# A change to a kernel

A Trainium2 kernel in raw Bass. Each change is traced through the code before it is run; then its result is given, and at the end why.

## The inputs

From the reference program:

~~~python
kernel_name = 'mk_hybrid_d2_jaxref_r8_af8f7c'
~~~

The reference program's inputs, by name, type and shape:

~~~text
L0_attn_a_x: float32 [4, 1024, 128]
L0_attn_a_W_in: float32 [512, 128]
L0_attn_a_conv_w: float32 [256, 4]
L0_attn_a_conv_b: float32 [256]
L0_attn_a_W_xproj: float32 [33, 256]
L0_attn_a_A_log: float32 [16]
L0_attn_a_D_param: float32 [256]
L0_attn_a_W_out: float32 [128, 256]
L0_attn_b_qkv_weight: float32 [384, 128]
L0_attn_b_proj_weight: float32 [128, 128]
L0_attn_b_proj_bias: float32 [128]
L0_ffn_router_W: float32 [128, 15]
L0_ffn_router_b: float32 [15]
L0_ffn_sW1: float32 [128, 128]
L0_ffn_sb1: float32 [128]
L0_ffn_sW2: float32 [128, 128]
L0_ffn_sb2: float32 [128]
L0_ffn_eW1: float32 [15, 128, 128]
L0_ffn_eb1: float32 [15, 128]
L0_ffn_eW2: float32 [15, 128, 128]
L0_ffn_eb2: float32 [15, 128]
L1_attn_a_Wq: float32 [128, 128]
L1_attn_a_Wk: float32 [128, 128]
L1_attn_a_Wv: float32 [128, 128]
L1_attn_a_Wbeta: float32 [64, 128]
L1_attn_a_bbeta: float32 [64]
L1_attn_a_Wmix: float32 [64, 128]
L1_attn_a_bmix: float32 [64]
L1_attn_a_Wout: float32 [128, 128]
L1_attn_a_bout: float32 [128]
L1_attn_a_ln_g: float32 [128]
L1_attn_a_ln_b: float32 [128]
L1_attn_b_W_qkv: float32 [384, 128]
L1_attn_b_b_qkv: float32 [384]
L1_attn_b_W_o: float32 [128, 128]
L1_attn_b_b_o: float32 [128]
L1_ffn_router_W: float32 [128, 15]
L1_ffn_router_b: float32 [15]
L1_ffn_sW1: float32 [128, 128]
L1_ffn_sb1: float32 [128]
L1_ffn_sW2: float32 [128, 128]
L1_ffn_sb2: float32 [128]
L1_ffn_eW1: float32 [15, 128, 128]
L1_ffn_eb1: float32 [15, 128]
L1_ffn_eW2: float32 [15, 128, 128]
L1_ffn_eb2: float32 [15, 128]
~~~

## The kernel

This version passes the check below. Parts that the changes do not touch are left out, as marked.

~~~python
from contextlib import ExitStack
import numpy as np
import concourse.bass as bass
from concourse import mybir
P = 128
BATCH, SEQ = 4, 1024
TILES = BATCH * SEQ // P
TPB = SEQ // P
GT = 4
BLK = GT * P
BLOCKS = TILES // GT
LN_EPS = 1e-5
# ... lines 13 to 20 left out
    def __init__(self, eng, sem, base=0):
        self.eng, self.sem, self.base, self.n = eng, sem, base, 0
# ... lines 23 to 37 left out
def shape_constants():
    ident = np.eye(P, dtype=np.float32)
# ... lines 40 to 80 left out
def select_parts():
    sel = np.zeros((P, 2, 2, P), np.float32)
    for c in range(P):
        head, d = c % 32 // 8, c % 8
        for i, parts in enumerate(((0, 1, 0), (0, 0, 1))):
# ... lines 86 to 88 left out
class Prenorm:
    def __init__(self, nc, ctx, const, x, name, xt_ps, parities=2):
        self.nc, self.const, self.x = nc, const, x
        def sb(n, shape):
            return ctx.enter_context(nc.sbuf_tensor(f"{name}_{n}", shape, F32))
        def sem(n):
            return nc.alloc_semaphore(f"{name}_{n}")
# ... lines 96 to 99 left out
        self.xn = sb("xn", [P, GT, P])
        self.xt = sb("xt", [P, parities, BLK])
        self.xt_ps = xt_ps
        self.stat_link, self.stats_ready = sem("stat_link"), sem("stats_ready")
        self.rstd_ready, self.xn_ready = sem("rstd_ready"), sem("xn_ready")
# ... lines 105 to 108 left out
    def moments(self, dve, q, tile=None):
        tile = tile or (lambda j: q * GT + j)
        dve.wait_ge(self.xn_ready, q)
# ... lines 112 to 124 left out
    def invert(self, pool, q):
        pool.wait_ge(self.stats_ready, q + 1)
        self.nc.gpsimd.tensor_tensor(self.rstd[:, :], self.mv[:, :, 1], self.const["minus_half"][:, 0:GT],
                                     ALU.pow).then_inc(self.rstd_ready, 1)
    def scale(self, dve, q, tile=None, xn_used=None, xn_free=None):
# ... lines 130 to 137 left out
        ins.then_inc(self.xn_ready, 1)
    def transpose(self, pe, q):
        pe.wait_ge(self.xn_ready, q + 1)
        pe.wait_ge(self.xt_ready, q)
        for j in range(GT):
            ins = pe.transpose(self.xt_ps[:, j, :], self.xn[:, j, :], self.const["ident"][:, :])
        ins.then_inc(self.xt_ps_ready, 1)
    def copy(self, act, q, p, xt_used=None):
        act.wait_ge(self.xt_ps_ready, q + 1)
        if xt_used is not None:
            act.wait_ge(*xt_used)
        self.nc.scalar.copy(self.xt[:, p, :], self.xt_ps[:, :, :]).then_inc(self.xt_ready, 1)
NS = 16
SW = 32
DI = 2 * P
HALVES = 2
CONV = 4
CHUNK = 32
CHUNKS = P // CHUNK
# ... lines 157 to 166 left out
        def sem(n):
            return nc.alloc_semaphore(f"{name}_{n}")
# ... lines 169 to 176 left out
def mamba_scan(nc, x, const, w, loads, name, y, gate, xc, flag, coef_dram):
    with ExitStack() as ctx:
        def sb(n, shape, dt=F32):
            return ctx.enter_context(nc.sbuf_tensor(f"{name}_{n}", shape, dt))
        def sem(n):
            return nc.alloc_semaphore(f"{name}_{n}")
# ... lines 183 to 190 left out
        norm = Prenorm(nc, ctx, const, x, name + "_n", parities=1, xt_ps=tr_ps)
# ... lines 192 to 213 left out
        sel = sb("sel", [P, 2 * CHUNKS])
# ... lines 215 to 274 left out
        def _(pe):
            pe.wait_ge(*all_of(*weights_first))
            pe.wait_ge(init_done, 1)
            def tokens(a, tr_free):
                pe.wait_ge(norm.xn_ready, a + 1)
# ... lines 280 to 358 left out
        def _(act):
# ... lines 360 to 365 left out
            def project(a):
                norm.copy(act, a, 0)
                for i in range(HALVES):
                    act.wait_ge(ring_ready, RING * a + i + 1)
                    act.wait_ge(halo_done, a)
                    nc.scalar.copy(xp[:, i, :, CONV - 1:], ring_ps[:, i, :, :]).then_inc(ring_used, 1)
# ... lines 372 to 381 left out
            def decays(a):
# ... lines 383 to 390 left out
                nc.scalar.activation(sel[:, :], small_ps[:, SEL:SEL + 2 * CHUNKS], ACT.Exp).then_inc(exps_done, 1)
# ... lines 392 to 394 left out
            def by_token(a):
                for i in range(HALVES):
                    act.wait_ge(ring_ready, RING * a + 4 + i + 1)
                    nc.scalar.copy(xtok[:, :, P * i:P * (i + 1)], ring_ps[:, i, :, :]).then_inc(ring_used, 1)
# ... lines 399 to 427 left out
        def _(dve):
# ... lines 429 to 446 left out
            def gates(a):
                for i in range(HALVES):
                    dve.wait_ge(tz_done, HALVES * a + i + 1)
                    nc.vector.scalar_tensor_tensor(gate[:, i, :, slice(a * P, (a + 1) * P)], tz[:, i, :, :], 1.0,
                                                   ring_ps[:, i, :, :], ALU.add, ALU.mult).then_inc(ring_used, 1)
# ... lines 452 to 498 left out
            def scan(tt, more):
                chain = Chain(dve, link_sem, 1 + STEPS * tt)
                link = chain.link
                now = slice(tt * P, (tt + 1) * P)
# ... lines 503 to 520 left out
                nc.vector.tensor_copy(bounds[:, :, now], tr_ps[:, 2:4, :]).then_inc(tr_used, 1)
# ... lines 522 to 534 left out
                for k in range(CHUNKS):
# ... lines 536 to 538 left out
                    nc.vector.scalar_tensor_tensor(h[:, k, :], h[:, (k - 1) % CHUNKS, :], sel[:, k:k + 1], u_ps[:, k, :],
                                                   ALU.mult, ALU.add).then_inc(h_ready, 1)
# ... lines 541 to 577 left out
def mamba_steps(nc, name, y, xc, flag, coef_dram):
    with ExitStack() as ctx:
# ... lines 580 to 588 left out
        def _(sp):
            failed = sp.value_load(flag[0:1, 0:1], min_val=0, max_val=1)
            with sp.If(failed > 0):
                with sp.Fori(0, PIECES) as n:
                    sp.wait_ge(rows_used, n)
                    src = coef_dram[bass.ds(n * STEP_ROWS, STEP_ROWS), :]
                    sp.dma_start(rows[:, :, :, :, :].rearrange("p t k b s -> p t (k b s)"),
                                 src.unsqueeze(0).to_broadcast([P, STEP_ROWS, 3 * BATCH * NS])).then_inc(rows_loaded, 16)
        @block.vector
        def _(dve):
            failed = dve.value_load(flag[0:1, 0:1], min_val=0, max_val=1)
            with dve.If(failed > 0):
# ... lines 601 to 603 left out
                with dve.Fori(0, PIECES) as n:
                    dve.wait_ge(rows_loaded, 16 * (n + 1))
                    chain = Chain(dve, step_link, 1 + n * (OPS * STEP_ROWS))
                    for r in range(STEP_ROWS):
# ... lines 608 to 610 left out
                        xt = xc[:, :, :, bass.ds(t, 1)].to_broadcast([P, HALVES, BATCH, NS])
# ... lines 612 to 621 left out
def mamba_output(nc, x, const, w, name, y, gate, xc):
    with ExitStack() as ctx:
        OUT_BANKS = 4
        o_ps = Banks(const["psum"]).take(OUT_BANKS, GT, P)
# ... lines 626 to 631 left out
        def _(dve):
# ... lines 633 to 645 left out
            def add(q):
                dve.wait_ge(o_ready, q + 1)
                xq = x[:, q * GT:(q + 1) * GT, :]
                nc.vector.tensor_tensor(xq, o_ps[:, q % OUT_BANKS, :, :], xq, ALU.add).then_inc(added, 1)
# ... lines 650 to 672 left out
def ffn_stage(nc, x, const, w, loaded, name, out=None, fetch=None):
    with ExitStack() as ctx:
        def sb(n, shape, dt=F32):
            return ctx.enter_context(nc.sbuf_tensor(f"{name}_{n}", shape, dt))
        def sem(n):
            return nc.alloc_semaphore(f"{name}_{n}")
# ... lines 679 to 681 left out
        norm = Prenorm(nc, ctx, const, x, name + "_n", xt_ps=banks.take(GT, P))
# ... lines 683 to 722 left out
        def _(pool):
# ... lines 724 to 739 left out
            pool.wait_ge(norm.xn_ready, 1)
# ... lines 741 to 811 left out
        def _(act):
            act.wait_ge(loaded[0], loaded[1])
            def copy_x(q, p):
                act.wait_ge(norm.xt_ps_ready, q + 1)
                nc.scalar.copy(xt_parts[:, p, 0, :], norm.xt_ps[:, :, :]).then_inc(xt_high, 1)
# ... lines 817 to 820 left out
            def relu(g, e):
                act.wait_ge(h_ready, NE * g + e + 1)
                act.wait_ge(y_ready, NE * g + e)
                nc.scalar.activation(h[:, e % H_RING, :], h_ps[:, e % 2, :], ACT.Relu,
                                     bias=w["b1"][:, e:e + 1]).then_inc(relu_done, 1)
            def copy_cwt(q, p):
                act.wait_ge(cwt_ps_ready, q + 1)
                nc.scalar.copy(cwt[:, p, :], cwt_ps[0:B2_ROWS, :, :]).then_inc(cwt_ready, 1)
# ... lines 829 to 840 left out
            for some in (slice(0, W1_PIECES[1]), slice(W1_PIECES[1], NE)):
                nc.scalar.copy(w1_parts[:, 0, some, :], w["w1"][:, some, :]).then_inc(w1_high, 1)
            nc.scalar.copy(b2_parts[:, :], w["b2"][:, :]).then_inc(b2_high, 1)
# ... lines 844 to 849 left out
        def _(dve):
            STEPS = 1 + 3 + 3
            def shift(q):
                chain = Chain(dve, dve_link, STEPS * q)
                dve.wait_ge(logit_ready, q + 1)
                nc.vector.tensor_tensor(prob[:, :, 0:E], logit_ps[:, :, 0:E],
                                        w["router_b"][:, :].unsqueeze(1).to_broadcast([P, GT, E]),
                                        ALU.add).then_inc(logit_used, 1)
# ... lines 858 to 925 left out
BPB = BLOCKS // BATCH
def linear_attention_stage(nc, x, const, w, loaded, name):
    with ExitStack() as ctx:
        def sb(n, shape, dt=F32):
            return ctx.enter_context(nc.sbuf_tensor(f"{name}_{n}", shape, dt))
        def sem(n):
            return nc.alloc_semaphore(f"{name}_{n}")
        banks = Banks(const["psum"])
        norm = Prenorm(nc, ctx, const, x, name + "_n", xt_ps=banks.take(GT, P))
# ... lines 935 to 948 left out
        heads_ready, bias_added = sem("heads_ready"), sem("bias_added")
# ... lines 950 to 954 left out
        def _(pool):
            pool.wait_ge(*loaded)
            def bias(q):
                pool.wait_ge(norm.xn_ready, q + 1)
                tiles = x[:, q * GT:(q + 1) * GT, :]
                nc.gpsimd.tensor_tensor(tiles, tiles, w["proj_row"][:, :].unsqueeze(1).to_broadcast([P, GT, P]),
                                        ALU.add).then_inc(bias_added, 1)
# ... lines 962 to 967 left out
        def _(pe):
            pe.wait_ge(*loaded)
            def project_in(q):
# ... lines 971 to 978 left out
                pe.matmul(q_ps[:, :], w["q"][:, :], norm.xt[:, p, :], start=True, stop=True).then_inc(q_ready, 1)
# ... lines 980 to 988 left out
            def ratio_parts(q):
                pe.wait_ge(heads_ready, q // BPB + 1)
# ... lines 991 to 1033 left out
        def _(act):
# ... lines 1035 to 1037 left out
            def features(q):
# ... lines 1039 to 1046 left out
                nc.scalar.activation(qt[:, q % BPB, :], q_ps[:, :], ACT.Relu).then_inc(qt_ready, 1)
            def copy_ratio(q):
# ... lines 1049 to 1051 left out
                nc.scalar.copy(rt[:, :], y_ps[:, :, :]).then_inc(rt_ready, 1)
# ... lines 1053 to 1067 left out
        def _(dve):
# ... lines 1069 to 1072 left out
            def heads(b):
                dve.wait_ge(vk_added, BPB * (b + 1))
                if b:
                    dve.wait_ge(nd_ready, BPB * b)
# ... lines 1077 to 1092 left out
            def add(q):
                dve.wait_ge(y_ready, q + 1)
                dve.wait_ge(bias_added, q + 1)
                xq = x[:, q * GT:(q + 1) * GT, :]
                nc.vector.tensor_tensor(xq, y_ps[:, :, :], xq, ALU.add).then_inc(x_done, 1)
# ... lines 1098 to 1132 left out
def retention_stage(nc, x, const, w, loaded, name, fetch=None):
    with ExitStack() as ctx:
        def sb(n, shape, dt=F32):
            return ctx.enter_context(nc.sbuf_tensor(f"{name}_{n}", shape, dt))
        def sem(n):
            return nc.alloc_semaphore(f"{name}_{n}")
        banks = Banks(const["psum"])
        y_ps = banks.take(GT, P)
        norm = Prenorm(nc, ctx, const, x, name + "_n", xt_ps=y_ps)
# ... lines 1142 to 1149 left out
        shift = sb("shift", [P, GT])
# ... lines 1151 to 1190 left out
        def _(pool):
            pool.wait_ge(*loaded)
            def invert(q):
                norm.invert(pool, q)
                pool.wait_ge(norm.rstd_ready, q + 1)
                nc.gpsimd.tensor_tensor(shift[:, :], norm.mv[:, :, 0], norm.rstd[:, :], ALU.mult).then_inc(shift_ready, 1)
# ... lines 1197 to 1202 left out
            def keep(a):
                pool.wait_ge(norm.xn_ready, a + 1)
# ... lines 1205 to 1210 left out
                nc.gpsimd.tensor_tensor(x[:, tiles, :], x[:, tiles, :], w["ln_b"][:, :].unsqueeze(1).to_broadcast(row),
                                        ALU.add).then_inc(res_ready, 1)
# ... lines 1213 to 1323 left out
        def _(act):
            act.wait_ge(*loaded)
            act.wait_ge(weights_ready, 3)
            def scale(q):
# ... lines 1328 to 1334 left out
                ins.then_inc(norm.xn_ready, 1)
            def decays(a):
                for i in range(DECAYS):
# ... lines 1338 to 1340 left out
                    nc.scalar.activation(th[:, i, :], ring_ps[:, (PAIRS * a + DECAY) % 2, i, :], ACT.Tanh,
                                         bias=half_b[:, i:i + 1], scale=0.5).then_inc(tanh_done, 1)
# ... lines 1343 to 1367 left out
            def copy_num(q, m):
# ... lines 1369 to 1372 left out
                nc.scalar.copy(num[:, m, :], num_ps[:, m, :]).then_inc(num_copied, 1)
            def copy_den(q):
# ... lines 1375 to 1377 left out
                nc.scalar.activation(rd[:, :, :], den_ps, ACT.Identity, bias=eps[:, :]).then_inc(den_copied, 1)
# ... lines 1379 to 1411 left out
        def _(dve):
# ... lines 1413 to 1421 left out
            def rope(a):
                now = slice(a % 2 * BLK, (a % 2 + 1) * BLK)
# ... lines 1424 to 1430 left out
            def features(a):
# ... lines 1432 to 1436 left out
                nc.vector.scalar_tensor_tensor(phi[:, p, :, :], rot[:, :, :], 0.0, ex[:, :, :], ALU.max, ALU.add)\
                    .then_inc(phi_ready, 1)
                dve.wait_ge(phi_ready, a + 1)
                for i, pair in enumerate(VALUES):
                    dve.wait_ge(ring_ready, len(JOBS) * a + 2 * pair + 2)
                    nc.vector.tensor_tensor(kv[:, p, 2 * i:2 * i + 2, :], ring_ps[:, (PAIRS * a + pair) % 2, :, :],
                                            phi[:, p, 1, :].unsqueeze(1).to_broadcast([P, 2, BLK]), ALU.mult)\
                        .then_inc(ring_used, 1)
            def scans(q, m):
# ... lines 1446 to 1450 left out
                for s in range(STATES):
                    ins = nc.vector.tensor_tensor_scan(
                        state[:, m, s, :], beta[:, p, m, :], phi[:, p, 1, :] if s == 0 else kv[:, p, s - 1, :],
                        state[:, m, s, BLK - 1:BLK] if p else 0.0, ALU.mult, ALU.add)
# ... lines 1455 to 1459 left out
                nc.vector.tensor_tensor(prod[:, 1:STATES, :], state[:, m, 1:STATES, :],
                                        phi[:, p, 0, :].unsqueeze(1).to_broadcast([P, HD4, BLK]), ALU.mult)\
                    .then_inc(num_prod, 1)
            def invert(q):
                dve.wait_ge(den_copied, q + 1)
                nc.vector.reciprocal(rd[:, :, :], rd[:, :, :]).then_inc(inverted, 1)
                dve.wait_ge(inverted, q + 1)
                dve.wait_ge(mix_ready, q + 1)
                nc.vector.tensor_tensor(rd[:, :, :], rd[:, :, :], mix[:, q % 2, :, :], ALU.mult).then_inc(rd_ready, 1)
# ... lines 1469 to 1473 left out
            def add_residual(q):
# ... lines 1475 to 1478 left out
                nc.vector.tensor_tensor(z[:, :, :], y_ps[:, :, :], res[:, q % KEPT, :, :], ALU.add).then_inc(z_ready, 1)
# ... lines 1480 to 1491 left out
            def finish(q):
                dve.wait_ge(zn_ready, q + 1)
                nc.vector.tensor_tensor(zn[:, :, :], zn[:, :, :], w["ln_g"][:, :].unsqueeze(1).to_broadcast([P, GT, P]),
# ... lines 1495 to 1497 left out
                nc.vector.tensor_tensor(xq, xq, zn[:, :, :], ALU.add).then_inc(x_done, 1)
# ... lines 1499 to 1502 left out
            for i in range(BLOCKS):
# ... lines 1504 to 1516 left out
                    finish(i - 1)
                invert(i)
            divide(BLOCKS - 1)
            add_residual(BLOCKS - 1)
            finish(BLOCKS - 1)
HEADS, HD = 16, 8
HT = 4
UNITS = BATCH * HT
PROBS = 4
VW = 32
KTS = ((0, 4), (1, 8))
E_STEPS = 2 * sum(n for _, n in KTS)
PV_STEPS = E_STEPS // 2
PV_LAG = 4
def exp_steps():
    return [(qb, kt, pair, kt == 0, kt == n - 1) for qb, n in KTS for kt in range(n) for pair in range(HT // 2)]
def max_jobs():
    jobs = []
    for i in range(TPB):
        for half in range(1 + i // GT):
            width = min(BLK, (i + 1) * P - half * BLK)
            heads = BLK // width
# ... lines 1539 to 1554 stand in the diff
        at = [[] for _ in range(E_STEPS)]
# ... lines 1556 to 1572 stand in the diff
            q = BPB * (b + 1)
            if t == 1:
                put((2, ("stat", q)), (6, ("xt", q)), (8, ("qk", q, 0)), (10, ("qk", q, 1)), (12, ("stat", q + 1)),
                    (16, ("v", q)), (17, ("xt", q + 1)), (19, ("qk", q + 1, 0)), (21, ("qk", q + 1, 1)))
            if t == 2:
                put(*zip((6, 8, 10, 15), stack_events(b + 1, 0)), (17, ("v", q + 1)))
            if t == 3:
                put(*zip((6, 8, 10, 15), stack_events(b + 1, 1)), *zip((17, 19, 21, 22), stack_events(b + 1, 2)))
        if u + 2 < UNITS:
            put((9, ("own", u + 2, 0)), (16, ("own", u + 2, 1)))
        units.append(at)
    end = [("oev", UNITS - 1, 1), ("otr", UNITS - 1, 1)] + output_events(BATCH - 1)
    return start, units, end
def output_events(b):
    return [("ao", b, 0), ("y", b, 0), ("ao", b, 1), ("y", b, 1)]
MISC = ("xt", "qk", "v", "st", "sh", "otr", "ao", "y")
def softmax_stage(nc, x, const, w, loaded, name):
    with ExitStack() as ctx:
        def sb(n, shape, dt=F32):
            return ctx.enter_context(nc.sbuf_tensor(f"{name}_{n}", shape, dt))
        def sem(n):
            return nc.alloc_semaphore(f"{name}_{n}")
        banks = Banks(const["psum"])
        e_ps = banks.take(2, 2, BLK)
        m_ps = banks.take(2, BLK)
        o_ps = banks.take(BLK)
        misc_ps = banks.take(GT, P)
        norm = Prenorm(nc, ctx, const, x, name + "_n", parities=1, xt_ps=misc_ps)
        xt = norm.xt[:, 0, :]
        sel = sb("sel", [P, HT, 2, 2, P], F32R)
        ident = sb("ident", [P, P], F32R)
        causal = sb("causal", [P, P], F32R)
        full = sb("full", [P, BLK])
        parts = sb("parts", [P, 2, 2, SEQ], F32R)
        stack = sb("stack", [P, HT, SEQ], F32R)
        keys = sb("keys", [P, 2, SEQ], F32R)
        v_pad = sb("v_pad", [P, 2, TPB, HEADS, VW])
        prob = sb("prob", [P, PROBS, 2, BLK])
        own = sb("own", [P, 3, HT, SEQ], F32R)
        mx = sb("mx", [P, TPB, 2, HT])
        neg = sb("neg", [P, 2, GT, P])
        shift = sb("shift", [P, BLK])
        o_sb = sb("o_sb", [P, BLK])
        rsum = sb("rsum", [P, GT, HT])
        ao = sb("ao", [P, TPB, HEADS, HD])
# ... lines 1618 to 1625 stand in the diff
        START, UNIT_EVENTS, END = softmax_events()
# ... lines 1627 to 1648 stand in the diff
            for u in range(UNITS):
                for n in range(E_STEPS):
                    step(u, n)
                    for ev in UNIT_EVENTS[u][n]:
                        event(*ev)
# ... lines 1654 to 1673 stand in the diff
                                            ALU.add).then_inc(bias_added, 1)
# ... lines 1675 to 1687 stand in the diff
                    pool.wait_ge(exp_done, E_STEPS * u + n + 1)
                    square = prob[:, (E_STEPS * u + n) % PROBS, :, low(n):low(n) + P]
                    nc.gpsimd.affine_select(square, square, [[0, 2], [1, P]], ALU.is_ge, 0.0, base=0,
                                            channel_multiplier=-1).then_inc(masked, 1)
            run(event, step)
        @block.tensor
# ... lines 1694 to 1707 stand in the diff
                    ins = pe.matmul(e_ps[:, n % 2, j, low(n):BLK], own[:, u % 3, 2 * pair + j, kt * P:(kt + 1) * P],
                                    stack[:, u % HT, qb * BLK + low(n):(qb + 1) * BLK], start=True, stop=True)
                ins.then_inc(score_ready, 1)
            def values(u, t):
                n = 2 * t
                qb, kt, _, first, last = ESTEPS[n]
# ... lines 1714 to 1723 stand in the diff
                                    start=first, stop=last, skip_group_check=True, tile_position=(0, VW * g))
                ins.then_inc(pv_done, 1)
            def step(u, n):
                if n % 2 == 0 and n >= PV_LAG:
                    values(u, (n - PV_LAG) // 2)
                elif n % 2 == 0 and u > 0:
                    values(u - 1, PV_STEPS + (n - PV_LAG) // 2)
# ... lines 1731 to 1757 stand in the diff
                    u, j = at
                    i, half, width, heads = MJOBS[j]
# ... lines 1760 to 1766 stand in the diff
                    per_head = bank[:, 0:width * len(heads)].rearrange("p (g k) -> p g k", k=width)
                    for n, g in enumerate(heads):
                        ins = pe.matmul(per_head[:, n, :], stack[:, u % HT, i * P:(i + 1) * P],
                                        own[:, u % 3, g, half * BLK:half * BLK + width],
                                        start=(n == 0), stop=half != i // GT)
                    if half == i // GT:
                        ins = pe.matmul(per_head[:, :, width - P:width], ident[:, :],
                                        causal[:, :].unsqueeze(1).to_broadcast([P, len(heads), P]),
                                        start=False, stop=True)
                    ins.then_inc(m_ready, 1)
                if kind == "sh":
# ... lines 1778 to 1799 stand in the diff
            values(UNITS - 1, PV_STEPS - 1)
            for ev in END:
                event(*ev)
        @block.scalar
        def _(act):
            act.wait_ge(*loaded)
            nc.scalar.copy(ident[:, :], const["ident"][:, :])
            nc.scalar.copy(causal[:, :], w["causal"][:, :])
            for t in range(HT):
                ins = nc.scalar.activation(sel[:, t, :, :, :], w["sel"][:, :, :, :], ACT.Copy, scale=w["head_rows"][:, t:t + 1])
            ins.then_inc(sel_ready, 1)
            def step(u, n):
                done = E_STEPS * u + n
                act.wait_ge(score_ready, done + 1)
                if done >= PROBS:
                    act.wait_ge(pv_done, (done - PROBS) // 2 + 1)
                nc.scalar.activation(prob[:, done % PROBS, :, low(n):BLK], e_ps[:, n % 2, :, low(n):BLK], ACT.Exp,
                                     scale=float(HD) ** -0.5).then_inc(exp_done, 1)
# ... lines 1818 to 1832 stand in the diff
                    if i == 0 and b > 0:
# ... lines 1834 to 1846 stand in the diff
                    act.wait_ge(pv_done, PV_STEPS * u + (KTS[0][1] if qb == 0 else PV_STEPS))
                    if k:
# ... lines 1849 to 1867 stand in the diff
                    for j in range(GT):
                        ins = nc.vector.tensor_scalar(norm.xn[:, j, :], x[:, q * GT + j, :], norm.mv[:, j, 0:1],
                                                      norm.rstd[:, j:j + 1], ALU.subtract, ALU.mult)
                    ins.then_inc(norm.xn_ready, 1)
# ... lines 1872 to 1886 stand in the diff
                    i, half, width, heads = MJOBS[j]
                    bank, _ = m_bank(u, j)
                    done = M_JOBS * u + j
                    dve.wait_ge(m_ready, done + 1)
                    nc.vector.tensor_reduce(mx[:, i, half, heads.start:heads.stop],
                                            bank[:, 0:width * len(heads)].rearrange("p (g k) -> p g k", k=width),
                                            AX.X, ALU.max).then_inc(m_done, 1)
                    if j in (M_FIRST - 1, M_JOBS - 1):
# ... lines 1895 to 1900 stand in the diff
                            nc.vector.tensor_tensor(top, top, mx[:, GT:TPB, 1, :], ALU.max).then_inc(top_ready, 1)
                            dve.wait_ge(top_ready, u + 1)
                        high = neg[:, qb, :, 0:P:32]
                        nc.vector.tensor_scalar(high.bitcast(F32R), top, -1.0, None, ALU.mult).then_inc(neg_link, 1)
                        dve.wait_ge(neg_link, 2 * u + qb + 1)
                        nc.vector.scalar_tensor_tensor(neg[:, qb, :, 1:P:32], top, -1.0, high, ALU.mult, ALU.subtract)\
                            .then_inc(neg_ready, 1)
                if kind == "otr":
                    u, qb = at
                    b, t = divmod(u, HT)
                    dve.wait_ge(misc_ready, place["otr", u, qb] + 1)
                    heads = misc_ps[:, :, :].rearrange("p t (h c) -> p t h c", c=VW)
                    nc.vector.reciprocal(rsum[:, :, :], heads[:, :, :, HD]).then_inc(rsum_ready, 1)
                    dve.wait_ge(rsum_ready, 2 * u + qb + 1)
                    nc.vector.tensor_tensor(ao[:, GT * qb:GT * (qb + 1), HT * t:HT * (t + 1), :], heads[:, :, :, 0:HD],
                                            wide(rsum[:, :, :], HD), ALU.mult).then_inc(misc_used, 1)
                if kind == "y":
                    b, p = at
                    q = BPB * b + p
                    dve.wait_ge(misc_ready, place["y", b, p] + 1)
                    dve.wait_ge(bias_added, q + 1)
                    xq = x[:, q * GT:(q + 1) * GT, :]
                    nc.vector.tensor_tensor(xq, misc_ps[:, :, :], xq, ALU.add).then_inc(misc_used, 1)
            run(event, lambda u, n: None)
            for ev in END:
                event(*ev)
def for_all(row):
    return row.to_broadcast([P] + list(row.shape)[1:])
def hybrid_kernel(nc, arrays, out):
    with ExitStack() as ctx:
        early = ctx.enter_context(ExitStack())
        def resident(prefix, ctx=ctx):
            names = [n for n in arrays if n.startswith(prefix)]
            homes, copies = {}, []
            for n in names:
                src, key = arrays[n], n[len(prefix):]
                if key.startswith("dram_"):
                    homes[key] = src
                    continue
# ... lines 1940 to 1945 left out
                copies.append((homes[key][index], src))
# ... lines 1947 to 1950 left out
        const, const_copies = resident("const_")
        const["psum"] = ctx.enter_context(nc.psum_tensor("psum", [P, 8, BLK], F32))
# ... lines 1953 to 1962 left out
        early_names = ("ident", "minus_half", "in", "a_log", "conv_w", "conv_b")
        weights_first = [c for n, c in zip(names, weights) if n in early_names]
        weights_rest = [c for n, c in zip(names, weights) if n not in early_names]
# ... lines 1966 to 1977 left out
        ffn1_copies = [(dst, for_all(arrays["ffn1_" + n]) if n in ROW_FOR_ALL else arrays["ffn1_" + n])
                       for n, (dst, _) in zip(ffn0, ffn0_copies)]
# ... lines 1980 to 2057 left out
~~~

## The check

Each version is built for the chip and then run in the instruction-level simulator with its race detector on. The run must end, and the outputs must be finite and agree with the reference within bounds. A version can fail by a data race, a semaphore race, a deadlock, NaN or inf, wrong values, a read of memory that it has not written, or a refusal by the build. The simulator fills memory that was never written with NaN and refuses most reads of bytes that still belong to an earlier tile. The race detector takes semaphore waits and drains, with what follows from them, as order. Queue order serves between TensorE's matmuls and transposes, except in the row-tile case below; on another engine it does not order a compute instruction's write after an earlier compute instruction's read, whatever the distance. It also counts as data races, when nothing orders them, two engines on one PSUM bank and 32-partition quadrant, reads included; two matmuls from different row tiles of one tiling mode into one bank and quadrant; and two Pool instructions in which different Q7 cores both read or both write the same 16 partitions, the cores being counted from each operand's start partition. A wait on an engine's compute instruction covers its earlier compute instructions. Most reads of SBUF or PSUM bytes last written under another tensor's name are refused, padding included.

## Change 1, to the kernel above

~~~diff
--- before.py
+++ after.py
@@ -1539,16 +1539,18 @@
             jobs += [(i, half, width, range(g, g + heads)) for g in range(0, HT, heads)]
     return jobs
 M_JOBS = len(max_jobs())
+FIRST_STEPS = 2 * KTS[0][1]
 M_FIRST = sum(i < GT for i, _, _, _ in max_jobs())
 def stack_events(b, t):
     return [("st", b, t, i, p) for p in range(2) for i in (1, 0)]
 def softmax_events():
     first, second = stack_events(0, 0), stack_events(0, 1)
-    start = [("stat", 0), ("xt", 0), ("qk", 0, 0), ("qk", 0, 1), first[0], first[1], ("own", 0, 0), ("v", 0), ("stat", 1)]
-    start += [("m", 0, j) for j in range(M_FIRST)]
-    start += [("xt", 1), ("qk", 1, 0), ("qk", 1, 1), first[2], first[3], ("own", 0, 1), ("sh", 0, 0)]
-    start += [("m", 0, j) for j in range(M_FIRST, M_FIRST + 10)] + [("v", 1)] + second[:2] + [("own", 1, 0)]
-    start += [("m", 0, j) for j in range(M_FIRST + 10, M_JOBS)] + second[2:] + [("own", 1, 1)]
+    def maxima(a, b):
+        return [("m", 0, j) for j in range(a, b)]
+    start = [("stat", 0), ("pad", 0), ("xt", 0), ("stat", 1), ("qk", 0, 1), ("qk", 0, 0)]
+    start += [first[0], ("own", 0, 0), ("v", 0), first[1]]
+    start += [("xt", 1)] + maxima(0, 4) + [("qk", 1, 1)] + maxima(4, 8) + [("qk", 1, 0)] + maxima(8, M_FIRST)
+    start += [first[2], ("sh", 0, 0), first[3], ("own", 0, 1)]
     units = []
     for u in range(UNITS):
         b, t = divmod(u, HT)
@@ -1556,17 +1558,26 @@
         def put(*pairs):
             for n, ev in pairs:
                 at[n].append(ev)
+        if u == 0:
+            late = M_JOBS - M_FIRST
+            for j in range(late):
+                at[j * FIRST_STEPS // late].append(("m", 0, M_FIRST + j))
+            for j in range(M_JOBS):
+                at[FIRST_STEPS + j * (E_STEPS - FIRST_STEPS) // M_JOBS].append(("m", 1, j))
+            put((1, ("v", 1)), *zip((2, 3, 5, 6), second), (3, ("own", 1, 0)), (6, ("own", 1, 1)))
+            put((4, ("bias", 0)), (5, ("bias", 1)), (FIRST_STEPS - 1, ("sh", 0, 1)))
+            put((9, ("oev", 0, 0)), *zip((10, 11, 13, 14), stack_events(0, 2)), (12, ("otr", 0, 0)), (15, ("sh", 1, 0)),
+                (12, ("own", 2, 0)), (16, ("own", 2, 1)), *zip((17, 18, 20, 21), stack_events(0, 3)), (19, ("pad", 1)))
+            units.append(at)
+            continue
         if u < UNITS - 1:
             for j in range(M_JOBS):
                 at[j * E_STEPS // M_JOBS].append(("m", u + 1, j))
         put((1, ("sh", u, 1)))
-        if u > 0:
-            put((1, ("oev", u - 1, 1)), (3, ("otr", u - 1, 1)))
+        put((1, ("oev", u - 1, 1)), (3, ("otr", u - 1, 1)))
         put((9, ("oev", u, 0)), (12, ("otr", u, 0)))
         if u < UNITS - 1:
             put((13 if t % 2 == 0 else 14, ("sh", u + 1, 0)))
-        if t == 0 and b == 0:
-            put(*zip((4, 6, 8, 10), stack_events(b, 2)), *zip((15, 17, 19, 21), stack_events(b, 3)))
         if t == 0 and b > 0:
             put(*zip((5, 6, 8, 9), output_events(b - 1)), *zip((10, 15, 18, 21), stack_events(b, 3)))
         if b < BATCH - 1:
@@ -1618,8 +1629,8 @@
         aot = sb("aot", [P, BLK])
         own_first, own_ready, top_ready = sem("own_first"), sem("own_ready"), sem("top_ready")
         sel_ready, pads_set, ones_set = sem("sel_ready"), sem("pads_set"), sem("ones_set")
-        misc_ready, misc_used, low_ready, bias_added = (
-            sem("misc_ready"), sem("misc_used"), sem("low_ready"), sem("bias_added"))
+        misc_ready, misc_used, spare_used, low_ready, bias_added = (
+            sem("misc_ready"), sem("misc_used"), sem("spare_used"), sem("low_ready"), sem("bias_added"))
         m_ready, m_done, neg_link, neg_ready = sem("m_ready"), sem("m_done"), sem("neg_link"), sem("neg_ready")
         score_ready, exp_done, masked, pv_done = sem("score_ready"), sem("exp_done"), sem("masked"), sem("pv_done")
         o_copied, rsum_ready, shift_added = sem("o_copied"), sem("rsum_ready"), sem("shift_added")
@@ -1627,22 +1638,35 @@
         ESTEPS, MJOBS = exp_steps(), max_jobs()
         everything = START + [ev for at in UNIT_EVENTS for step in at for ev in step] + END
         place = {ev: n for n, ev in enumerate(ev for ev in everything if ev[0] in MISC)}
+        lows = {ev[1:]: n for n, ev in enumerate(ev for ev in everything if ev[0] == "qk")}
+        start_misc = sum(ev[0] in MISC for ev in START)
+        spare_ps = o_ps.rearrange("p (t k) -> p t k", t=GT)
+        SPARE_USES = start_misc // 2
+        def in_spare(ev):
+            return place[ev] < start_misc and place[ev] % 2 == 1
+        def bank_of(*ev):
+            return spare_ps if in_spare(ev) else misc_ps
+        def uses_ahead(*ev):
+            n = place[ev]
+            return n // 2 if n < start_misc else n - SPARE_USES
+        def used_by(*ev):
+            return spare_used if in_spare(ev) else misc_used
+        def freed(*ev):
+            return used_by(*ev), uses_ahead(*ev) + 1
         diagonal = [kt - GT * qb for qb, kt, _, _, _ in ESTEPS]
         masks = [sum(d >= 0 for d in diagonal[:n + 1]) for n in range(E_STEPS)]
         MASKS = masks[-1]
         def low(n):
             return P * max(diagonal[n], 0)
-        def stacked(u, p):
-            return max(place["st", *divmod(u, HT), i, p] for i in range(2)) + 1
         def own_rows(eng, u, p, done):
             now = slice(p * BLK, (p + 1) * BLK)
             four = [P, HT, BLK]
             eng.tensor_tensor(own[:, u % 3, :, now], keys[:, u % 2, now].unsqueeze(1).to_broadcast(four),
                               w["head_rows"][:, :].unsqueeze(2).to_broadcast(four), ALU.mult).then_inc(done, 1)
         def m_bank(u, j):
-            if u == 0 and j % 6 >= 2:
-                return e_ps[:, (j % 6 - 2) // 2, j % 2, :], 6
-            return (m_ps[:, j % 6, :], 6) if u == 0 else (m_ps[:, j % 2, :], 2)
+            if u == 0 and j < M_FIRST:
+                return (m_ps[:, j % 6, :] if j % 6 < 2 else e_ps[:, (j % 6 - 2) // 2, j % 2, :]), 6
+            return m_ps[:, (M_JOBS * u + j) % 2, :], 2
         def run(event, step):
             for ev in START:
                 event(*ev)
@@ -1654,20 +1678,24 @@
         block = ctx.enter_context(nc.Block())
         @block.gpsimd
         def _(pool):
-            nc.gpsimd.memset(v_pad[:, :, :, :, HD + 1:VW], 0.0)
-            nc.gpsimd.memset(v_pad[:, :, :, :, HD:HD + 1], 1.0).then_inc(ones_set, 1)
             pool.wait_ge(*loaded)
             def event(kind, *at):
+                if kind == "pad":
+                    h, = at
+                    pool.wait_ge(norm.xn_ready, 1)
+                    nc.gpsimd.memset(v_pad[:, h, :, :, HD + 1:VW], 0.0)
+                    nc.gpsimd.memset(v_pad[:, h, :, :, HD:HD + 1], 1.0).then_inc(ones_set, 1)
                 if kind == "own":
                     u, p = at
                     if u > 0:
-                        pool.wait_ge(misc_used, place["st", *divmod(u, HT), 1, p] + 1)
+                        pool.wait_ge(*freed("st", *divmod(u, HT), 1, p))
                         if u >= 3:
                             pool.wait_ge(score_ready, E_STEPS * (u - 2))
                         own_rows(nc.gpsimd, u, p, own_ready)
                 if kind == "stat":
+                    norm.invert(pool, at[0])
+                if kind == "bias" or kind == "stat" and at[0] >= BPB:
                     q, = at
-                    norm.invert(pool, q)
                     pool.wait_ge(norm.xn_ready, q + 1)
                     tiles = x[:, q * GT:(q + 1) * GT, :]
                     nc.gpsimd.tensor_tensor(tiles, tiles, w["o_row"][:, :].unsqueeze(1).to_broadcast([P, GT, P]),
@@ -1675,13 +1703,13 @@
                 if kind == "qk":
                     q, i = at
                     now = slice(q % BPB * BLK, (q % BPB + 1) * BLK)
-                    pool.wait_ge(misc_used, place["qk", q, i] + 1)
+                    pool.wait_ge(*freed("qk", q, i))
                     nc.gpsimd.tensor_tensor(parts[:, i, 1, now], full[:, :], parts[:, i, 0, now], ALU.subtract)\
                         .then_inc(low_ready, 1)
                 if kind == "sh":
                     u, qb = at
                     shifted = stack[:, u % HT, qb * BLK:(qb + 1) * BLK]
-                    pool.wait_ge(misc_used, place["sh", u, qb] + 1)
+                    pool.wait_ge(*freed("sh", u, qb))
                     nc.gpsimd.tensor_tensor(shifted, shifted, shift[:, :], ALU.add).then_inc(shift_added, 1)
             def step(u, n):
                 if diagonal[n] >= 0:
@@ -1694,14 +1722,12 @@
         def _(pe):
             pe.wait_ge(*loaded)
             pe.wait_ge(sel_ready, 1)
-            pe.wait_ge(ones_set, 1)
-            pe.wait_ge(pads_set, 1)
             def scores(u, n):
                 qb, kt, pair, _, _ = ESTEPS[n]
                 if n == 0 or (n % E_STEPS and ESTEPS[n - 1][0] != qb):
                     pe.wait_ge(shift_added, 2 * u + qb + 1)
                 if u == 0 and n == 0:
-                    pe.wait_ge(m_done, M_JOBS)
+                    pe.wait_ge(m_done, M_FIRST)
                 if E_STEPS * u + n >= 2:
                     pe.wait_ge(exp_done, E_STEPS * u + n - 1)
                 for j in range(2):
@@ -1714,10 +1740,12 @@
                 pe.wait_ge(exp_done, E_STEPS * u + n + 2)
                 if diagonal[n] >= 0:
                     pe.wait_ge(masked, MASKS * u + masks[n + 1])
-                if first:
-                    pe.wait_ge(o_copied, 2 * u + qb) if u or qb else None
-                if u % HT == 0 and t in (0, 4):
-                    pe.wait_ge(misc_used, place["v", BPB * (u // HT) + 1] + 1)
+                if first and (u or qb):
+                    pe.wait_ge(o_copied, 2 * u + qb)
+                elif first:
+                    pe.wait_ge(spare_used, SPARE_USES)
+                if u % HT == 0 and t in (0, KTS[0][1]):
+                    pe.wait_ge(*freed("v", BPB * (u // HT) + t // KTS[0][1]))
                 for g in range(HT):
                     ins = pe.matmul(o_ps[VW * g:VW * (g + 1), low(n):BLK], v_pad[:, u // HT % 2, kt, HT * (u % HT) + g, :],
                                     prob[:, (E_STEPS * u + n + g // 2) % PROBS, g % 2, low(n):BLK],
@@ -1731,27 +1759,29 @@
                 scores(u, n)
             def event(kind, *at):
                 if kind in MISC:
-                    here = place[kind, *at]
-                    if here:
-                        pe.wait_ge(misc_used, here)
+                    ps, ahead = bank_of(kind, *at), uses_ahead(kind, *at)
+                    if ahead:
+                        pe.wait_ge(used_by(kind, *at), ahead)
                 if kind == "xt":
                     q, = at
                     pe.wait_ge(norm.xn_ready, q + 1)
                     for j in range(GT):
-                        ins = pe.transpose(misc_ps[:, j, :], norm.xn[:, j, :], const["ident"][:, :])
+                        ins = pe.transpose(ps[:, j, :], norm.xn[:, j, :], const["ident"][:, :])
                     ins.then_inc(misc_ready, 1)
                 if kind == "qk":
                     q, i = at
-                    pe.matmul(misc_ps[:, :, :], w["qk"][:, i, :], xt, start=True, stop=True).then_inc(misc_ready, 1)
+                    pe.wait_ge(*freed("xt", q))
+                    pe.matmul(ps[:, :, :], w["qk"][:, i, :], xt, start=True, stop=True).then_inc(misc_ready, 1)
                 if kind == "v":
+                    pe.wait_ge(*freed("xt", *at))
                     for j in range(GT):
-                        ins = pe.matmul(misc_ps[:, j, :], xt[:, j * P:(j + 1) * P], w["v"][:, :], start=True, stop=True)
+                        ins = pe.matmul(ps[:, j, :], xt[:, j * P:(j + 1) * P], w["v"][:, :], start=True, stop=True)
                     ins.then_inc(misc_ready, 1)
                 if kind == "st":
                     b, t, i, p = at
-                    pe.wait_ge(low_ready, 2 * (BPB * b + p) + i + 1)
+                    pe.wait_ge(low_ready, lows[BPB * b + p, i] + 1)
                     for part in range(2):
-                        ins = pe.matmul(misc_ps[:, :, :], sel[:, t, i, part, :], parts[:, i, part, p * BLK:(p + 1) * BLK],
+                        ins = pe.matmul(ps[:, :, :], sel[:, t, i, part, :], parts[:, i, part, p * BLK:(p + 1) * BLK],
                                         start=(part == 0), stop=(part == 1))
                     ins.then_inc(misc_ready, 1)
                 if kind == "m":
@@ -1760,7 +1790,8 @@
                     bank, back = m_bank(u, j)
                     if j in (0, M_FIRST):
                         p = int(j > 0)
-                        pe.wait_ge(misc_used, stacked(u, p))
+                        for part in range(2):
+                            pe.wait_ge(*freed("st", *divmod(u, HT), part, p))
                         pe.wait_ge(*((own_first, p + 1) if u == 0 else (own_ready, 2 * (u - 1) + p + 1)))
                     if M_JOBS * u + j >= back:
                         pe.wait_ge(m_done, M_JOBS * u + j + 1 - back)
@@ -1778,22 +1809,22 @@
                     u, qb = at
                     pe.wait_ge(neg_ready, 2 * u + qb + 1)
                     for j in range(GT):
-                        ins = pe.transpose(misc_ps[:, j, :], neg[:, qb, j, :], const["ident"][:, :])
+                        ins = pe.transpose(ps[:, j, :], neg[:, qb, j, :], const["ident"][:, :])
                     ins.then_inc(misc_ready, 1)
                 if kind == "otr":
                     u, qb = at
                     pe.wait_ge(o_copied, 2 * u + qb + 1)
                     for j in range(GT):
-                        ins = pe.transpose(misc_ps[:, j, :], o_sb[:, j * P:(j + 1) * P], const["ident"][:, :])
+                        ins = pe.transpose(ps[:, j, :], o_sb[:, j * P:(j + 1) * P], const["ident"][:, :])
                     ins.then_inc(misc_ready, 1)
                 if kind == "ao":
                     b, p = at
                     for j in range(GT):
-                        ins = pe.transpose(misc_ps[:, j, :], ao[:, GT * p + j, :, :], const["ident"][:, :])
+                        ins = pe.transpose(ps[:, j, :], ao[:, GT * p + j, :, :], const["ident"][:, :])
                     ins.then_inc(misc_ready, 1)
                 if kind == "y":
                     for j in range(GT):
-                        ins = pe.matmul(misc_ps[:, j, :], aot[:, j * P:(j + 1) * P], w["o"][:, :], start=True, stop=True)
+                        ins = pe.matmul(ps[:, j, :], aot[:, j * P:(j + 1) * P], w["o"][:, :], start=True, stop=True)
                     ins.then_inc(misc_ready, 1)
             run(event, step)
             values(UNITS - 1, PV_STEPS - 2)
@@ -1818,15 +1849,16 @@
             def event(kind, *at):
                 if kind in ("xt", "qk", "st", "sh", "ao"):
                     act.wait_ge(misc_ready, place[kind, *at] + 1)
+                    ps, used = bank_of(kind, *at), used_by(kind, *at)
                 if kind == "xt":
-                    nc.scalar.copy(xt, misc_ps[:, :, :]).then_inc(misc_used, 1)
+                    nc.scalar.copy(xt, ps[:, :, :]).then_inc(used, 1)
                 if kind == "qk":
                     q, i = at
-                    if 2 * q + i:
-                        act.wait_ge(low_ready, 2 * q + i)
-                    nc.scalar.activation(full[:, :], misc_ps[:, :, :], ACT.Identity, bias=w["qk_b"][:, i:i + 1])
-                    nc.scalar.activation(parts[:, i, 0, q % BPB * BLK:(q % BPB + 1) * BLK], misc_ps[:, :, :], ACT.Identity,
-                                         bias=w["qk_b"][:, i:i + 1]).then_inc(misc_used, 1)
+                    if lows[q, i]:
+                        act.wait_ge(low_ready, lows[q, i])
+                    nc.scalar.activation(full[:, :], ps[:, :, :], ACT.Identity, bias=w["qk_b"][:, i:i + 1])
+                    nc.scalar.activation(parts[:, i, 0, q % BPB * BLK:(q % BPB + 1) * BLK], ps[:, :, :], ACT.Identity,
+                                         bias=w["qk_b"][:, i:i + 1]).then_inc(used, 1)
                 if kind == "st":
                     b, t, i, p = at
                     u, now = HT * b + t, slice(p * BLK, (p + 1) * BLK)
@@ -1834,13 +1866,13 @@
                         act.wait_ge(score_ready, E_STEPS * (u - HT + 1))
                     if i == 1 and u >= 2:
                         act.wait_ge(*((own_first, 2) if u == 2 else (own_ready, 2 * (u - 2))))
-                    nc.scalar.activation(stack[:, t, now] if i == 0 else keys[:, u % 2, now], misc_ps[:, :, :], ACT.Identity,
-                                         bias=w["shift_rows"][:, i:i + 1]).then_inc(misc_used, 1)
+                    nc.scalar.activation(stack[:, t, now] if i == 0 else keys[:, u % 2, now], ps[:, :, :], ACT.Identity,
+                                         bias=w["shift_rows"][:, i:i + 1]).then_inc(used, 1)
                 if kind == "sh":
                     u, qb = at
                     if 2 * u + qb:
                         act.wait_ge(shift_added, 2 * u + qb)
-                    nc.scalar.copy(shift[:, :], misc_ps[:, :, :]).then_inc(misc_used, 1)
+                    nc.scalar.copy(shift[:, :], ps[:, :, :]).then_inc(used, 1)
                 if kind == "oev":
                     u, qb = at
                     k = 2 * u + qb
@@ -1849,19 +1881,19 @@
                         act.wait_ge(misc_ready, place["otr", *divmod(k - 1, 2)] + 1)
                     nc.scalar.copy(o_sb[:, :], o_ps[:, :]).then_inc(o_copied, 1)
                 if kind == "ao":
-                    nc.scalar.copy(aot[:, :], misc_ps[:, :, :]).then_inc(misc_used, 1)
+                    nc.scalar.copy(aot[:, :], ps[:, :, :]).then_inc(used, 1)
             run(event, step)
             for ev in END:
                 event(*ev)
         @block.vector
         def _(dve):
-            nc.vector.memset(neg[:, :, :, :], 0.0).then_inc(pads_set, 1)
             dve.wait_ge(*loaded)
-            dve.wait_ge(pads_set, 1)
             def event(kind, *at):
                 if kind == "stat":
                     q, = at
                     norm.statistics(dve, q)
+                    if q == 0:
+                        nc.vector.memset(neg[:, :, :, :], 0.0).then_inc(pads_set, 1)
                     dve.wait_ge(norm.rstd_ready, q + 1)
                     if q:
                         dve.wait_ge(misc_ready, place["xt", q - 1] + 1)
@@ -1872,15 +1904,16 @@
                 if kind == "v":
                     q, = at
                     dve.wait_ge(misc_ready, place["v", q] + 1)
-                    dve.wait_ge(ones_set, 1)
+                    dve.wait_ge(ones_set, min(q // BPB, 1) + 1)
                     heads = [P, GT, HEADS, HD]
+                    ps = bank_of("v", q)
                     nc.vector.tensor_tensor(v_pad[:, q // BPB % 2, q % BPB * GT:(q % BPB + 1) * GT, :, 0:HD],
-                                            misc_ps[:, :, :].rearrange("p t (h d) -> p t h d", d=HD),
+                                            ps[:, :, :].rearrange("p t (h d) -> p t h d", d=HD),
                                             w["v_row"][:, :].rearrange("p (h d) -> p h d", d=HD).unsqueeze(1)
-                                            .to_broadcast(heads), ALU.add).then_inc(misc_used, 1)
+                                            .to_broadcast(heads), ALU.add).then_inc(used_by("v", q), 1)
                 if kind == "own" and at[0] == 0:
                     u, p = at
-                    dve.wait_ge(misc_used, place["st", 0, 0, 1, p] + 1)
+                    dve.wait_ge(*freed("st", 0, 0, 1, p))
                     own_rows(nc.vector, u, p, own_first)
                 if kind == "m":
                     u, j = at
@@ -1895,6 +1928,7 @@
                         qb = int(j > M_FIRST)
                         top = mx[:, GT * qb:GT * (qb + 1), 0, :]
                         dve.wait_ge(m_done, done + 1)
+                        dve.wait_ge(pads_set, 1)
                         if u:
                             dve.wait_ge(misc_ready, place["sh", u - 1, qb] + 1)
                         if qb == 1:
~~~

### Trace

1. The hunks in order.
   - Schedule: `FIRST_STEPS` is new. START is rebuilt, with a "pad" kind and stat 1 earlier. Unit 0 gets its own list and `continue`.
   - Names: semaphore `spare_used`; `lows`, `start_misc`, `spare_ps` (the `o_ps` bank), `in_spare`, `uses_ahead`, `freed`. `stacked` goes. `m_bank` uses `e_ps` only for j < M_FIRST.
   - Pool: `v_pad` memsets become "pad" events, the bias of q = 0, 1 becomes a "bias" event, and waits become `freed`.
   - PE: the ones_set and pads_set waits go, `m_done` falls to M_FIRST, waits on spare and xt are added, the wait on v becomes `freed`, and `ps` replaces `misc_ps`.
   - ACT: `ps` and `used`; `lows` in the qk wait.
   - DVE: the `neg` memset moves into stat 0, `ones_set` is waited per half, and `pads_set` is waited before `neg` is written.

2. Constants. `max_jobs` gives 1+2+4+4 = 11 jobs for i < 4, so M_FIRST = 11. For i ≥ 4 there are 16 + 11 = 27, so M_JOBS = 38. E_STEPS = 24, FIRST_STEPS = 8, PV_STEPS = 12.
   MISC places in START: xt0 0, qk(0,1) 1, qk(0,0) 2, st(i1,p0) 3, v0 4, st(i0,p0) 5, xt1 6, qk(1,1) 7, qk(1,0) 8, st(i1,p1) 9, sh00 10, st(i0,p1) 11. So start_misc = 12 and SPARE_USES = 6. The odd places, all qk or st, are in `o_ps` and are drained by ACT alone.

3. Do the counts match? For n < 12, `n // 2` earlier uses lie in the same bank: place 7 waits spare ≥ 3 (1, 3, 5), place 10 waits misc ≥ 5 (0, 2, 4, 6, 8). For n ≥ 12, `n - 6`: v1 at place 12 waits misc ≥ 6, exactly the six even places. The counts are exact at both ends.

4. Can different increments meet a `misc_used` wait? ACT and DVE both increment it. PE issues each use of the bank only after `pe.wait_ge(used_by(kind, *at), ahead)`, and the drain waits for that use's `misc_ready`. So the n-th increment is ordered before the n+1-th. `misc_ready` has PE alone, in order. No semaphore race.

5. `xt` is now read without the old full misc wait. PE qk and v have `pe.wait_ge(*freed("xt", q))`: xt0 gives misc ≥ 1, xt1 gives misc ≥ 4 (xt0, qk00, v0, xt1). Overwriting: ACT copies xt1 after `misc_ready` 7, and PE issues v0, qk00 and qk01 before that transpose. The Trainium skill states that matmuls complete in program order, so the reads are over. v1 (unit 0, step 1) precedes xt 2 (unit 1).

6. In START the qk order is 1 before 0. `lows` gives (0,1) 0, (0,0) 1, (1,1) 2, (1,0) 3. ACT waits `low_ready` ≥ lows before rewriting `full`; Pool increments in the same event order. st(i1,p0) waits ≥ 1, st(i0,p0) ≥ 2, st(i1,p1) ≥ 3, st(i0,p1) ≥ 4. Unit 1 puts qk at 8, 10, 19, 21, so lows go on from 4 in event order. Pool's wait on `parts` also covers the preceding `full` activation.

7. START as queues, for deadlock. PE: xt0, qk01 (misc 1), qk00, st (low 1, spare 1), v0 (misc 2), st (low 2, spare 2), xt1 (misc 3, xn_ready 2), m0-3 (spare 2 and 3, own_first 1), and on to place 11 (spare 5, low 4). Pool: stat0, pad0 (xn_ready 1), stat1, qk01, qk00, qk11, qk10, sh00. DVE: stat0, stat1 (misc_ready 1), own00 (spare 2), v0, m0 onward, own01 (spare 5). Each wait points to an event earlier in the common order, or earlier within the same event. pad0 stands after stat0, so scale 0 has its rstd. No cycle.

8. Pool's stat 1 no longer waits `xn_ready` itself. Could `invert(1)` overwrite `rstd` while scale 0 reads it? `moments` has `dve.wait_ge(self.xn_ready, q)`, and `invert` waits `stats_ready` q + 1 = 2. The body of `statistics` is left out, but stat 1's statistics follow xn_ready ≥ 1 through `moments`. The chain scale 0, xn_ready, stats_ready, invert 1 orders it.

9. Maxima banks. m j = 0..10 cycle over six banks with wait j - 5. j = 11 goes to `m_ps` 1 and waits m_done ≥ 10, while that bank's last user was j = 7; j = 12 waits 11, last user j = 6. The bank goes by (M_JOBS * u + j) % 2, so u = 1 continues the alternation. `scores(0,0)` needs `e_ps` free: only j ≤ 10 use it, and `m_done` ≥ 11 covers all of them.

10. Do late maxima meet their operands? m11 waits spare 5 and 6 and own_first 2. The 27 jobs fall in steps 0 to 7, the last at 26*8//27 = 7, appended before sh(0,1) at 7. `scores(0,8)` waits shift_added ≥ 2 after that event. sh00 changes stack columns 0:512, while the late jobs read i ≥ 4. m(1,0) is at step 8, after PE's sh(0,1) waited neg_ready ≥ 2, so rewriting `mx` follows both reads by `top`: DVE's same-engine write after read is ordered through PE. m(1,10) is at 12, sh(1,0) at 15; m(1,37) at 23, sh(1,1) at unit 1 step 1.

11. Does `o_ps` serve two masters? `values(0,0)` comes at step 4 and `pe.wait_ge(spare_used, SPARE_USES)` waits for 6, ACT's last read. Later MISC uses have place ≥ 12 and go to `misc_ps`. The first value matmul of each column group has start = True over its quadrant, so old bits do not matter. The rearranged `[P, 4, 128]` view is one bank, the layout `misc_ps` already has; `Banks` is left out, but its results are sliced as views elsewhere.

12. `v_pad` padding: pad 0 precedes v0, whose DVE add waits ones_set ≥ 1; PE's `freed("v", 0)` is misc ≥ 3 and inherits that. At t = 4 it waits v1: misc ≥ 7. Tiles 4..7 are first read at t = 8. pad 1 is at step 19 of unit 0; v2 comes in unit 1 and waits 2. The ones memset follows the zero memset on Pool, on disjoint columns, both from partition 0.

13. `neg`: memset, pads_set, `dve.wait_ge(pads_set, 1)`, writes, neg_ready, then PE's transpose. PE's dropped wait is therefore inherited.

14. Unit 0's other events. st(0,1) at 2, 3, 5, 6 with own(1,0) at 3 and own(1,1) at 6; st(0,2) at 10 to 14 with own at 12 and 16; each own follows its i = 1 st. Rewriting `keys` waits own_first 2 for u = 2 and own_ready 2 for u = 3. Pool adds bias 0 and 1 at steps 4 and 5, in order, and the "y" wait q + 1 still holds. Every MISC event appears once, so `place` is unique. ACT's oev at 9 waits pv_done 4, given by PE at step 10 before any PE wait on ACT's step 10; no cycle. Pool's own(1,0) waits misc ≥ 8 (v1 is 7, st is 8), and PE reaches both without Pool's later work.

15. Weighing. No fault was met. The riskiest access is the use of the `o_ps` bank for early projections, closed by `pe.wait_ge(spare_used, SPARE_USES)` together with the per-bank `uses_ahead`. What remains is the hidden text of `statistics` and `Banks`. The forecast is that the version passes.

Verdict before the run: it passes the check (chance of passing: 88 in 100).

### Result

The version passed the check. It also gave the right result on a Trainium2 chip.

## Why change 1 passed

A near version failed with a data race:

~~~text
RaceCondition: Single-core race (core 0)
WRITE(soft_n_xt) without proper synchronization with prior op READ(soft_n_xt) which is PE instruction #4254, but this WRITE is only synchronized with PE instructions through #4253.
Prior Instruction I-16007 :  PE Matmult out=[dt.float32@psum_set+3072:[[4096, 128], [1, 512]]] in=[dt.float32@soft_n_xt_set:[[512, 128], [1, 512]], dt.float32@s_soft_qk_set+128:[[256, 128], [1, 128]]] start_tensor_calc=True stop_tensor_calc=True tile_size=(128, 128) tile_position=(0, 0)  update:S[soft_misc_ready]++1
[cut]
~~~

From that version to this one:

~~~diff
--- before.py
+++ after.py
@@ -1548,7 +1548,8 @@
     def maxima(a, b):
         return [("m", 0, j) for j in range(a, b)]
-    start = [("stat", 0), ("pad", 0), ("xt", 0), ("stat", 1), ("qk", 0, 1), ("qk", 0, 0)] + first[:2] + [("own", 0, 0)]
+    start = [("stat", 0), ("pad", 0), ("xt", 0), ("stat", 1), ("qk", 0, 1), ("qk", 0, 0)]
+    start += [first[0], ("own", 0, 0), ("v", 0), first[1]]
     start += [("xt", 1)] + maxima(0, 4) + [("qk", 1, 1)] + maxima(4, 8) + [("qk", 1, 0)] + maxima(8, M_FIRST)
-    start += [("v", 0), first[2], ("sh", 0, 0), first[3], ("own", 0, 1)]
+    start += [first[2], ("sh", 0, 0), first[3], ("own", 0, 1)]
     units = []
     for u in range(UNITS):
@@ -1770,6 +1771,8 @@
                 if kind == "qk":
                     q, i = at
+                    pe.wait_ge(*freed("xt", q))
                     pe.matmul(ps[:, :, :], w["qk"][:, i, :], xt, start=True, stop=True).then_inc(misc_ready, 1)
                 if kind == "v":
+                    pe.wait_ge(*freed("xt", *at))
                     for j in range(GT):
                         ins = pe.matmul(ps[:, j, :], xt[:, j * P:(j + 1) * P], w["v"][:, :], start=True, stop=True)
~~~

The easiest break is the read of `xt`. With one bank, each use waited for the previous drain, so a projection followed ACT's copy of the transpose. With two banks that no longer follows: qk(0,1) has place 1, goes to `spare_ps`, and `uses_ahead` is 0, so no bank wait holds it. `pe.wait_ge(*freed("xt", q))` restores the order: `misc_used` ≥ 1 for block 0, ≥ 4 for block 1.

The near version lacks that line. Its message names a matmul reading `soft_n_xt`, weight offset +128 (i = 1), output +3072: 3072 / 512 = 6, the bank after four of `e_ps` and two of `m_ps`. There qk(1,1) has place 6, in the misc bank, so the read is qk(0,1). The WRITE, ordered only through #4253, is likely ACT's copy of block 0, which waits for the transposes alone. The rule, from the check's text and the message: reads and writes on two engines need a semaphore order.

The near START also placed v0 after xt1, so v0 would have projected block 1 (not run). The passing START puts v0 before xt1, and v waits too. Overwriting by xt1 is safe because ACT waits `misc_ready` 7, after PE's earlier reads.

The trace in hindsight. The forecast was right. Step 5 decided it: it quotes the `freed("xt", q)` wait and counts 1 and 4, and step 7 repeats "qk01 (misc 1)". Step 15 ranked the `o_ps` reuse as riskiest, whereas the near run shows the `xt` read broke first; step 5 had closed that read. Step 8 rested on the left-out `statistics`, and step 11 on the left-out `Banks`; the pass settles both for the simulator. The chip's right result was reported separately.

To carry over. When a shared staging bank is split in two, recheck every SBUF buffer whose write-before-read order came only from the single bank's turn-taking; here the projections placed in the second bank, qk(0,1) and qk(1,1), needed their own wait on the copy that fills `xt`, while the bank waits of the others already covered it.
